# A change to a kernel

A Trainium2 kernel in raw Bass. Each change is traced through the code before it is run; then its result is given, and at the end why.

## The inputs

The reference program's inputs, by name, type and shape:

~~~text
L0_attn_x: float32 [4, 512, 128]
L0_attn_w_qkv: float32 [384, 128]
L0_attn_b_qkv: float32 [384]
L0_attn_w_out: float32 [128, 128]
L0_attn_b_out: float32 [128]
L0_ffn_Wg: float32 [128, 8]
L0_ffn_W1: float32 [8, 128, 256]
L0_ffn_b1: float32 [8, 256]
L0_ffn_W2: float32 [8, 256, 128]
L0_ffn_b2: float32 [8, 128]
L0_c: float32 [4, 128]
L0_wmod: float32 [128, 768]
L1_attn_Wq: float32 [128, 128]
L1_attn_Wk: float32 [128, 128]
L1_attn_Wv: float32 [128, 128]
L1_attn_Wo: float32 [128, 128]
L1_attn_bo: float32 [128]
L1_attn_betas: float32 [1, 4, 1, 1]
L1_attn_mem: float32 [4, 32, 32]
L1_attn_z: float32 [4, 32, 1]
L1_ffn_Wqkv: float32 [6, 128, 3072]
L1_ffn_q_scale: float32 [6, 64]
L1_ffn_k_scale: float32 [6, 64]
L1_ffn_Wo: float32 [6, 1024, 128]
L1_ffn_ln_g: float32 [6, 128]
L1_ffn_ln_b: float32 [6, 128]
L1_ffn_W1: float32 [6, 128, 682]
L1_ffn_b1: float32 [6, 682]
L1_ffn_W2: float32 [6, 341, 128]
L1_ffn_b2: float32 [6, 128]
L1_c: float32 [4, 128]
L1_wmod: float32 [128, 768]
~~~

## The kernel

This version passes the check below. Parts that the changes do not touch are left out, as marked.

~~~python
import math
from contextlib import ExitStack
import numpy as np
import concourse.bass as bass
from concourse import mybir
F32 = mybir.dt.float32
F32R = mybir.dt.float32r
BF16 = mybir.dt.bfloat16
ALU = mybir.AluOpType
ACT = mybir.ActivationFunctionType
AX = mybir.AxisListType
P = 128
B = 4
S = 512
T = S // P
EPS = 1e-5
BIG = -1e30
H0, D0 = 16, 8
NE, FH = 8, 256
H1, D1 = 4, 32
DEPTH, HL, DL, WIN = 6, 16, 64, 32
INNER = HL * DL
PAIRS = HL // 2
DI = int(P * 4 * 2 / 3)
CH = [(0, P), (P, P), (2 * P, DI - 2 * P)]
FFC = len(CH)
GW = 32
G = P // GW
PADH = 32
NMOD = 12
SA, CA, GA, SB, CB, GB = range(6)
# ... lines 32 to 51 left out
    sc = base[None, :] ** power[:, None]
    sc = np.concatenate([sc, sc], -1)
# ... lines 54 to 64 left out
    def __init__(self, eng, sem, base=0):
        self.eng, self.sem, self.base, self.n = eng, sem, base, 0
    def do(self, ins):
        self.mark(ins)
        self.settle()
    def mark(self, ins):
        ins.then_inc(self.sem, 1)
        self.n += 1
    def settle(self):
        self.eng.wait_ge(self.sem, self.base + self.n)
DVE_A = 64
def build(nc, ins, out):
    ctx = ExitStack()
    with ctx:
        def sb(name, shape, dt=F32):
            return ctx.enter_context(nc.sbuf_tensor(name, shape, dt))
        def here():
            return (nc.sbuf_base + 31) // 32 * 32
        def sem(name):
            return ctx.enter_context(nc.semaphore(name))
# ... lines 85 to 115 left out
        w2 = sb("w2", [P, FFC, P])
        qks = sb("qks", [P, 2, DEPTH + 1, DL])
        lcol = sb("lcol", [P, DEPTH, 9])
        lcur = sb("lcur", [P, 9])
        rtab = sb("rtab", [P, 4, T, DL])
        rnext = wT[:, :, :].rearrange("p (k a) (b d) -> p k (a b) d", k=4, b=2)
        XT = sb("XT", [P, B * S])
        YT = sb("YT", [P, B * S])
# ... lines 124 to 139 left out
        ARENA = 27504
        arena = sb("arena", [P, ARENA])
        class Area:
            def __init__(self):
                self.at = 0
            def take(self, *shape, part=P):
                n = int(np.prod(shape))
                v = arena[0:part, self.at:self.at + n]
                self.at += n
                assert self.at <= ARENA, self.at
                if len(shape) == 2:
                    v = v.rearrange("p (a b) -> p a b", b=shape[1])
                if len(shape) == 3:
                    v = v.rearrange("p (a b c) -> p a b c", b=shape[1], c=shape[2])
                return v
# ... lines 155 to 198 left out
        PT = a.take(PAIRS, P)
        oT = a.take(PAIRS, S)
        ge = a.take(FFC, S)
        fa = a.take(FFC, S)
        V2 = slab[:, 0:G * INNER].rearrange("p (b w f) -> p b w f", b=2, w=G)
        On = slab[:, G * INNER:(G + 1) * INNER]
        pj = ctx.enter_context(nc.psum_tensor("pj", [P, 2, S], F32))
        tr = ctx.enter_context(nc.psum_tensor("tr", [P, 2, S], F32))
        sc = ctx.enter_context(nc.psum_tensor("sc", [P, 2, S], F32))
        oo = ctx.enter_context(nc.psum_tensor("oo", [P, 2, S], F32))
        STACK = [pj[:, 0], pj[:, 1], tr[:, 0], tr[:, 1]]
        SBANK = [pj[:, 0], pj[:, 1], sc[:, 0]]
        TBANK = [tr[:, 0], tr[:, 1], sc[:, 1]]
# ... lines 212 to 241 left out
        wh_ok, wl_ok = (sem("wq_h"), sem("wk_h"), sem("wv_h")), (sem("wq_l"), sem("wk_l"), sem("wv_l"))
        pj_mm, sq_ev, rot_ev, ss_ok, qk_rdy, v_cp = (
            sem("pj_mm"), sem("sq_ev"), sem("rot_ev"), sem("ss_ok"), sem("qk_rdy"), sem("v_cp"))
        qk_tr, qk_cp, sc_mm, t_sub, e_exp, ri_ok = (
            sem("qk_tr"), sem("qk_cp"), sem("sc_mm"), sem("t_sub"), sem("e_exp"), sem("ri_ok"))
        e_tr, on_ok, on_tr = sem("e_tr"), sem("on_ok"), sem("on_tr")
        v2_in = (sem("v2_even"), sem("v2_odd"))
        pt_cp, o_mm, o_cp, wo_mm, y_att, xs_f = (
            sem("pt_cp"), sem("o_mm"), sem("o_cp"), sem("wo_mm"), sem("y_att"), sem("xs_f"))
        w1_mm, gelu_ev, ff_ev, w2_mm, y_ff = (
            sem("w1_mm"), sem("gelu_ev"), sem("ff_ev"), sem("w2_mm"), sem("y_ff"))
        lnb_in, lnb_var, lnb_rstd, lnb_norm, lnb_back, lnb_out = (
            sem("lnb_in"), sem("lnb_var"), sem("lnb_rstd"), sem("lnb_norm"), sem("lnb_back"), sem("lnb_out"))
        masked, tab_ok = sem("masked"), sem("tab_ok")
# ... lines 256 to 260 left out
        LNA = (ln_in, ln_var, ln_rstd, ln_norm, ln_back, ln_out, ln_bn, ln_ag)
        LNB = (lnb_in, lnb_var, lnb_rstd, lnb_norm, lnb_back, lnb_out, lnb_bn, lnb_ag)
        LNA_BANKS = [(tr[:, 0], tr[:, 1]) if i in (0, 7) else (sc[:, 1], oo[:, 1]) if i in (3, 4)
                     else (oo[:, 0], oo[:, 1]) for i in range(8)]
        LN_COLS = ((CA, SA), (CB, SB), (6 + CA, 6 + SA), (6 + CB, 6 + SB))
        FFB = (sc, tr, oo)
        LD_W = (ld_q, ld_k, ld_v)
        LNB_BANKS = (oo[:, 0], oo[:, 1])
        def wait(eng, s_, v_):
            if not (isinstance(v_, int) and v_ <= 0):
                eng.wait_ge(s_, v_)
        def apart(eng):
            eng.sem_inc(passed, 1)
        block = ctx.enter_context(nc.Block())
        N_CONST = []
        NB = DEPTH * B
        NTILE = NB * T
# ... lines 278 to 308 left out
            def load(dst, src, late=0):
                sp.dma_start(dst, src, allow_slow_non_contiguous=True).then_inc((ld_const, ld_late)[late], 16)
                N_CONST.append(late)
# ... lines 312 to 331 left out
            def load_x(b):
                sp.wait_ge(x_tr, b + 1)
                sp.dma_start(xtok, x_v[bass.ds(b, 1)].rearrange("a p t k -> (a p) t k")).then_inc(ld_x, 16)
# ... lines 335 to 361 left out
            def qkv_weights(l, k):
                wait(sp, pj_mm, (l * (T * B) - 1) * 6 + 2 + 2 * k)
                apart(sp)
                sp.dma_start(wqkv[:, k, :],
                             ins["L1_ffn_Wqkv"][bass.ds(l, 1), :, k * INNER:(k + 1) * INNER]
                             .rearrange("a k n -> (a k) n")).then_inc(LD_W[k], 16)
            def wo_weights(l):
                wait(sp, wo_mm, l * (2 * B))
                apart(sp)
                sp.dma_start(wo[:, :, :], w_v[bass.ds(l, 1)].rearrange("a k p n -> (a k) p n")
                             ).then_inc(ld_wo, 16)
            def ff_weights(l):
                wait(sp, w2_mm, l * B)
                apart(sp)
                sp.dma_start(w1[:, :], ins["L1_ffn_W1"][bass.ds(l, 1)].rearrange("a k n -> (a k) n")
                             ).then_inc(ld_ff, 16)
                for k, (o, n) in enumerate(CH):
                    sp.dma_start(w2[0:n, k, :],
                                 ins["L1_ffn_W2"][bass.ds(l, 1), o:o + n, :].rearrange("a k n -> (a k) n")
                                 ).then_inc(ld_ff, 16)
# ... lines 382 to 423 left out
        def places(p, k, u_):
            hb = p * 2 * (H0 + H1) + (2 * H0 * k + (H0, H1)[k] * u_)
            return (p * 2 + u_, hb, hb * T, p * 10 + (8 + u_ if k else 4 * u_), p * 4 + 2 * k + u_,
                    1 + u_ + 4 * k)
        @block.tensor
        def _(pe):
            def mm(o, l, r, start=True, stop=True, **k):
                return nc.tensor.matmul(o, l, r, start=start, stop=stop, **k)
            def tp(o, i):
                return nc.tensor.transpose(o, i, ident[0:i.shape[0], 0:i.shape[0]])
            def norm_in(sems, bank, src):
                for t in range(T):
                    last = tp(bank[:, t * P:(t + 1) * P], src[:, t * P:(t + 1) * P])
                last.then_inc(sems[0], 1)
            def norm_back(sems, bank, k):
                pe.wait_ge(sems[3], k + 1)
                for t in range(T):
                    last = tp(bank[:, t * P:(t + 1) * P], xn[:, t, :])
                last.then_inc(sems[4], 1)
            def ln_in_(i):
                norm_in(LNA, LNA_BANKS[i][0], xcur[:, i % 2, :])
            def ln_back_(p, i):
                norm_back(LNA, LNA_BANKS[i][1], p * 8 + i)
# ... lines 447 to 458 left out
            def attention(p, k, u_):
# ... lines 460 to 463 left out
                if k == 1:
                    mm(sc[:, 1], wT[:, wk, :], h_).then_inc(qk_mm, 1)
                for i in range(2 * G):
                    if i >= len(STACK):
                        pe.wait_ge(st_lo, ab * 2 * G + i - 3)
                    mm(STACK[i % 4], wst[:, k, i % 2, i // 2, :], h_).then_inc(st_mm, 1)
                    if i == 3:
                        for t in range(T):
# ... lines 472 to 482 left out
                def group_out(g):
                    pe.wait_ge(o_copied, gb + g + 1)
                    for t in range(T):
                        last = tp(oo[:, g % 2, t * P:(t + 1) * P], OTs[:, t * P:(t + 1) * P])
                    last.then_inc(o_tr, 1)
# ... lines 488 to 536 left out
                pe.wait_ge(of_ev, ab + 1)
                mm(pj[:, 0], wT[:, 4 * k + 3, :], oTs[:, :]).then_inc(prj, 1)
                pe.wait_ge(x_add, p * 6 + 4 * k + u_ + 1)
            def experts(p, u_):
# ... lines 541 to 546 left out
                def up(e):
                    for c in range(2):
                        if e >= 1:
                            pe.wait_ge(m_relu, (b * NE + e) * 2 - 1 + c)
                        mm(pj[:, c], mw1[:, e, c * P:(c + 1) * P], h_).then_inc(m_h, 1)
                def spread(e):
                    if e >= 2:
                        pe.wait_ge(m_sc, b * NE + e - 1)
                    for t in range(T):
                        w = rt[:, 11, t * NE + e:t * NE + e + 1].broadcast_to([P, P])
                        last = tp(tr[:, e % 2, t * P:(t + 1) * P], w)
                    last.then_inc(m_bc, 1)
                def down(e):
                    pe.wait_ge(m_sc, b * NE + e + 1)
                    for c in range(2):
                        last = mm(oo[:, 0], mw2[:, e, c, :], hsc[:, e % 2, c, :], start=False,
                                  stop=(e == NE - 1 and c == 1))
                    last.then_inc(m_y, 1)
# ... lines 565 to 584 left out
            with pe.Fori(0, B // 2) as p:
# ... lines 586 to 602 left out
                pe.wait_ge(y_in, p * 2 + 3)
            def project(g, t, c):
                if c < 2:
                    wait(pe, v_cp, g * 2 - 1 + c)
                else:
                    pe.wait_ge(rot_ev, g * 4 + c - 1)
                x_, w_ = slice(t * P, (t + 1) * P), slice(c % 2 * S, (c % 2 + 1) * S)
                k = c // 2
                mm(pj[:, c % 2], xs_hi[:, x_], w_hi[k][:, w_], stop=False)
                mm(pj[:, c % 2], xs_hi[:, x_], w_lo[:, k, w_], start=False, stop=False)
                mm(pj[:, c % 2], xs_lo[:, x_], w_hi[k][:, w_], start=False).then_inc(pj_mm, 1)
            def turn(g, t, j):
                pe.wait_ge(qk_rdy, g * 2 + j // 2 + 1)
                for u in range(4):
                    pr = 4 * (j % 2) + u
                    last = tp(tr[:, j % 2, u * P:(u + 1) * P], ra[:, t % 2, j // 2, pr * P:(pr + 1) * P])
                last.then_inc(qk_tr, 1)
            def turn_probs(g, j):
                for u in range(4):
                    pr = 4 * j + u
                    last = tp(tr[:, j, u * P:(u + 1) * P], Ex[:, 2 * pr:2 * pr + 2, :])
                last.then_inc(e_tr, 1)
            def turn_out(g, j):
                pe.wait_ge(on_ok, g + 1)
                for u in range(4):
                    pr = 4 * j + u
                    last = tp(tr[:, j, u * P:(u + 1) * P], On[:, pr * P:(pr + 1) * P])
                last.then_inc(on_tr, 1)
            def window_scores(g, t):
                pe.wait_ge(qk_cp, g * 4 + 4)
                pe.wait_ge(masked, g + 1)
                apart(pe)
                for pr in range(PAIRS):
                    for u in range(2):
                        d = slice(u * DL, (u + 1) * DL)
                        for w in range(G):
                            last = mm(sc[w * WIN:(w + 1) * WIN, u, pr * 2 * WIN:(pr + 1) * 2 * WIN],
                                      qT[d, pr, w * WIN:(w + 1) * WIN],
                                      kT[d, pr, t * P + w * WIN:t * P + (w + 2) * WIN],
                                      start=False, stop=True, skip_group_check=True)
                last.then_inc(sc_mm, 1)
            def values(n, g, t):
                pe.wait_ge(pt_cp, g * 2 + 2)
                pe.wait_ge(v2_in[t % 2], (n * 20 + 10 * (t // 2) + 10) * 16 if t % 2 else
                           (n * 18 + 10 * (t // 2) + 8) * 16)
                wait(pe, on_ok, g)
                apart(pe)
                for pr in range(PAIRS):
                    for u in range(2):
                        d = slice(u * DL, (u + 1) * DL)
                        for w in range(G):
                            q = slice(w * WIN, (w + 1) * WIN)
                            last = mm(oo[q, u, pr * DL:(pr + 1) * DL], PT[d, pr, q],
                                      V2[d, t % 2, w, pr * DL:(pr + 1) * DL], skip_group_check=True)
                last.then_inc(o_mm, 1)
            def ff_up(m, k):
                o, w = CH[k]
                mm(FFB[k][0:w, 0], w1[:, DI + o:DI + o + w], hB)
                mm(FFB[k][0:w, 1], w1[:, o:o + w], hB).then_inc(w1_mm, 1)
            def slot(s_):
                l, b, t, n, g = s_.l, s_.b, s_.t, s_.n, s_.g
                new, c_, d_, m1, m2 = s_.new, s_.c_, s_.d_, s_.m1, s_.m2
                n2, t2 = (n, t - 2) if t >= 2 else (n - 1, t + 2)
                tiles = g - 2 if new or b == 0 and t < 3 else NTILE
                def values_():
                    if t == 0 and m1 is not None:
                        pe.wait_ge(lnb_out, m1)
                        pe.wait_ge(y_att, m1 * 2 + 1)
                    if t == 3 and m1 is not None:
                        pe.wait_ge(lnb_norm, m1 + 1)
                    values(n2, g - 2, t2)
                def turn_probs_():
                    pe.wait_ge(e_exp, g - 1)
                    for j in range(2):
                        if c_:
                            pe.wait_ge(qk_cp, g * 4 - 4 + j + 1)
                        else:
                            pe.wait_ge(o_cp, g * 2 - 6 + j + 1)
                        turn_probs(g - 2, j)
                def turn_q():
                    for j in range(2):
                        if isinstance(g, int) and g == 2:
                            pe.wait_ge(qk_cp, 2 + j + 1)
                        wait(pe, o_cp, g * 2 - 6 + j + 1)
                        turn(g - 1, t - 1, j)
                def turn_k():
                    for j in range(2):
                        if d_:
                            pe.wait_ge(pt_cp, g * 2 - 4 + j + 1)
                        else:
                            pe.wait_ge(qk_cp, g * 4 - 4 + j + 1)
                        turn(g - 1, t - 1, 2 + j)
                def out_():
                    for j in range(2):
                        if c_:
                            pe.wait_ge(qk_cp, g * 4 - 4 + 2 + j + 1)
                        else:
                            pe.wait_ge(pt_cp, g * 2 - 4 + j + 1)
                        if t == 0 and m2 is not None:
                            pe.wait_ge(ff_ev, m2 * FFC + 2)
                        turn_out(g - 2, j)
                def wo_half(m, i):
                    pe.wait_ge(o_cp, (m * T + 2 + 2 * i) * 2)
                    half = slice(i * (S // 2), (i + 1) * (S // 2))
                    for p_ in range(PAIRS):
                        last = mm((oo, sc)[i][:, 0, half], wo[:, p_, :], oT[:, p_, half], start=(p_ == 0),
                                  stop=(p_ == PAIRS - 1))
                    if i == 1:
                        last = mm(sc[:, 0, 0:S // 2], w_hi[0][:, 0:P], xs_hi[:, 0:S // 2], start=False,
                                  skip_group_check=True)
                    last.then_inc(wo_mm, 1)
                if new:
                    if b == 0 and t == 0:
                        pe.wait_ge(wl_ok[0], l + 1)
                    if t < 2:
                        pe.wait_ge(xs_l, n * 2 + t + 1)
                    project(g, t, 0)
                    project(g, t, 1)
                if c_:
                    turn_q()
                if t == 0 and m2 is not None:
                    pe.wait_ge(t_sub, g - 1 if c_ else NTILE)
                    pe.wait_ge(lnb_out, m2 + 1)
                    if b == 2:
                        pe.wait_ge(ld_ff, s_.l2 * 64 + 64)
                    ff_up(m2, 0)
                if t in (1, 2) and (m1, m2)[t % 2] is not None:
                    pe.wait_ge(t_sub, g - 1 if c_ else NTILE)
                if t == 1 and m2 is not None:
                    for k, (o, w) in enumerate(CH):
                        pe.wait_ge(ff_ev, m2 * FFC + 3)
                        last = mm(sc[:, 0], w2[0:w, k, :], fa[0:w, k, :], start=(k == 0), stop=(k == FFC - 1))
                    last.then_inc(w2_mm, 1)
                if t == 2 and m1 is not None:
                    wo_half(m1, 1)
                if d_:
                    turn_probs_()
                if new:
                    if b == 0 and t == 0:
                        pe.wait_ge(wl_ok[1], l + 1)
                    project(g, t, 2)
                if d_:
                    values_()
                if c_:
                    turn_k()
                if new:
                    project(g, t, 3)
                if t == 0 and m2 is not None:
                    if c_:
                        pe.wait_ge(qk_cp, g * 4)
                    ff_up(m2, 1)
                if c_:
                    window_scores(g - 1, (t - 1) % T)
                if new:
                    if b == 0 and t == 0:
                        pe.wait_ge(wl_ok[2], l + 1)
                    project(g, t, 4)
                if t == 3 and m1 is not None:
                    pe.wait_ge(on_ok, g - 1 if d_ else NTILE)
                    norm_back(LNB, LNB_BANKS[1], m1)
                if t == 0 and m2 is not None:
                    pe.wait_ge(on_ok, g - 1 if d_ else NTILE)
                    ff_up(m2, 2)
                if d_:
                    out_()
                if t == 2 and m1 is not None:
                    pe.wait_ge(xs_f, m1 + 1)
                    pe.wait_ge(on_ok, g - 1 if d_ else NTILE)
                    norm_in(LNB, LNB_BANKS[0], xsF)
                if new:
                    project(g, t, 5)
                if new and t == 3:
                    if b == 0:
                        pe.wait_ge(ld_wo, l * 16 + 16)
                    pe.wait_ge(on_ok, g - 1)
                    wo_half(n, 0)
            for u in range(2):
                mm(sc[:, u], ident[:, :], YT[:, 0:S])
            run_slots(pe, slot)
            pe.wait_ge(y_ff, NB + 1)
            with pe.Fori(0, B) as b:
                pe.wait_ge(x_fin, b + 1)
# ... lines 785 to 789 left out
        def _(ve):
            v = nc.vector
            def ln_stats(sems, bank, k):
                ve.wait_ge(sems[0], k + 1)
                for t in range(T):
                    last = v.bn_stats(stats[:, t, :], bank[:, t * P:(t + 1) * P])
                last.then_inc(sems[6], 1)
                ve.wait_ge(sems[6], k + 1)
                apart(ve)
                for t in range(T):
                    last = v.bn_aggr(mv[:, t, :], stats[:, t, :])
                last.then_inc(sems[7], 1)
                ve.wait_ge(sems[7], k + 1)
                v.tensor_scalar(rstd[:, :], mv[:, :, 1], EPS, None, ALU.add).then_inc(sems[1], 1)
            def ln_apply(sems, bank, k):
                ve.wait_ge(sems[2], k + 1)
                for t in range(T):
                    last = v.tensor_scalar(xn[:, t, :], bank[:, t * P:(t + 1) * P], mv[:, t, 0:1],
                                           rstd[:, t:t + 1], ALU.subtract, ALU.mult)
                last.then_inc(sems[3], 1)
            def ln_first(p, i):
                ln_stats(LNA, LNA_BANKS[i][0], p * 8 + i)
            def ln_second(p, i):
                ln_apply(LNA, LNA_BANKS[i][0], p * 8 + i)
# ... lines 814 to 855 left out
            def attention(p, k, u_, ch):
# ... lines 857 to 862 left out
                def low(i):
                    g_, j = i // 2, i % 2
                    q = slice((j + 1) * GW, (j + 2) * GW)
                    dst = (Qst, Kst)[j][q, g_, :]
                    ve.wait_ge(st_hi, ab * 2 * G + i + 1)
                    v.scalar_tensor_tensor(out=dst, in0=STACK[i % 4][q], scalar=bst[q, k, j, g_:g_ + 1],
                                           in1=dst, op0=ALU.add, op1=ALU.subtract).then_inc(st_lo, 1)
                for i in range(5):
                    low(i)
# ... lines 872 to 882 left out
                if k == 1:
# ... lines 884 to 886 left out
                    v.scalar_tensor_tensor(out=sqT, in0=qTs, scalar=0.0, in1=eq_, op0=ALU.max,
                                           op1=ALU.add).then_inc(elu_s, 1)
                    ve.wait_ge(mem_mm, b + 1)
                    for t in range(T):
# ... lines 891 to 903 left out
                def group_out(g):
                    ve.wait_ge(o_tr, gb + g + 1)
                    ch.do(v.reciprocal(rinv[:, 4 * g:4 * g + 4, :], rsum[:, 4 * g:4 * g + 4, :]))
                    o = Otok.rearrange("p t (h d) -> p t h d", d=d)[:, :, 4 * g:4 * g + 4, :]
                    i_ = oo[:, g % 2].rearrange("p (t h d) -> p t h d", t=T, d=PADH)[:, :, :, 0:d]
                    for t in range(T):
                        last = v.tensor_tensor(o[:, t], i_[:, t], rinv[:, 4 * g:4 * g + 4, t].unsqueeze(2)
                                               .broadcast_to([P, 4, d]), ALU.mult)
                    last.then_inc(o_tok, 1)
# ... lines 913 to 940 left out
                if k == 1:
# ... lines 942 to 946 left out
                    ch.do(ins_)
                    v.tensor_tensor(Otok, Otok, Am, ALU.add).then_inc(mixed, 1)
                ve.wait_ge(prj, ab + 1)
                g_ = 6 * k + GA
                ch.do(v.tensor_scalar(tmp[:, :], pj[:, 0], bout[:, k:k + 1], mcur[:, u_, g_:g_ + 1],
                                      ALU.add, ALU.mult))
                v.tensor_tensor(xc, xc, tmp[:, :], ALU.add).then_inc(x_add, 1)
                if k == 1:
                    ve.wait_ge(x_add, p * 6 + 5 + u_)
                    ch.do(v.tensor_copy(XT[:, bass.ds(b * S, S)], xc))
            def experts(p, u_, ch):
                b, li = p * 2 + u_, 3 + u_
                xc = xcur[:, u_, :]
                R = [rt[:, k].rearrange("p (t e) -> p t e", e=NE) for k in range(12)]
                def wide(k):
                    return rs4[:, k].unsqueeze(2).broadcast_to([P, T, NE])
# ... lines 963 to 970 left out
                def pick(src, m, eq, key, first, s):
                    ch.do(v.tensor_reduce(rs4[:, m], R[src], AX.X, ALU.max))
                    ch.do(v.tensor_tensor(R[eq], R[src], wide(m), ALU.is_equal))
                    ch.do(v.tensor_tensor(R[key], R[eq], rev[:, :, :], ALU.mult))
                    ch.do(v.tensor_reduce(rs4[:, s], R[key], AX.X, ALU.max))
                    ch.do(v.tensor_tensor(R[first], rev[:, :, :], wide(s), ALU.is_equal))
# ... lines 977 to 985 left out
                ve.wait_ge(s_tr, b + 1)
                v.tensor_copy(sT[0:NE, :], sc[0:NE, 0, :]).then_inc(s_ev, 1)
                for e in range(NE):
                    if e == 2:
# ... lines 990 to 1000 left out
                ch.do(v.tensor_scalar(tmp[:, :], oo[:, 0], mcur[:, u_, GB:GB + 1], None, ALU.mult))
                v.tensor_tensor(xc, xc, tmp[:, :], ALU.add).then_inc(x_add, 1)
            with ve.Fori(0, B // 2) as p:
                ch = Chain(ve, dve_c, p * DVE_A + dve_setup)
# ... lines 1005 to 1007 left out
                for u_ in range(2):
                    ve.wait_ge(x_tr, p * 2 + u_ + 2)
                    v.tensor_copy(xcur[:, u_, :], tr[:, u_]).then_inc(x_in, 1)
                ln_first(p, 0)
                ln_second(p, 0)
# ... lines 1013 to 1036 left out
            def lengths(g, c):
                k, hf = c // 2, c % 2
                v.tensor_reduce(ss[:, k, hf * PAIRS:(hf + 1) * PAIRS, 0],
                                sq[:, c % 2].rearrange("p (h d) -> p h d", d=DL), AX.X, ALU.add
                                ).then_inc(ss_ok, 1)
            def clamp(g, k):
                ve.wait_ge(ss_ok, g * 4 + 2 * k + 2)
                wait(ve, qk_rdy, g * 2 - 2 + k + 1)
                apart(ve)
                v.tensor_reduce(rr[:, k, :], ss[:, k, :, :], AX.X, ALU.max).then_inc(r_ok, 1)
            def soft1(g):
                ve.wait_ge(sc_mm, g + 1)
                s_v = sc[:, :, :].rearrange("p u (a b) -> p (u a) b", b=2 * WIN)
                v.tensor_reduce(mx, s_v, AX.X, ALU.max).then_inc(mx_ok, 1)
                ve.wait_ge(mx_ok, g + 1)
                v.tensor_tensor(Tm.rearrange("p (a u) b -> p u a b", u=2),
                                sc[:, :, :].rearrange("p u (a b) -> p u a b", b=2 * WIN),
                                mx.rearrange("p (u a) -> p u a", u=2).unsqueeze(3)
                                .broadcast_to([P, 2, PAIRS, 2 * WIN]), ALU.subtract).then_inc(t_sub, 1)
            def soft2(g):
                ve.wait_ge(e_exp, g + 1)
                v.tensor_reduce(sm, Ex, AX.X, ALU.add).then_inc(sm_ok, 1)
                ve.wait_ge(sm_ok, g + 1)
                v.reciprocal(ri, sm).then_inc(ri_ok, 1)
            def weighted(g):
                ve.wait_ge(ri_ok, g + 1)
                wait(ve, on_tr, g * 2)
                ve.wait_ge(o_mm, g + 1)
                apart(ve)
                v.tensor_tensor(On.rearrange("p (a u d) -> p u a d", u=2, d=DL),
                                oo[:, :, :].rearrange("p u (a d) -> p u a d", d=DL),
                                ri.rearrange("p (a u) -> p u a", u=2).unsqueeze(3)
                                .broadcast_to([P, 2, PAIRS, DL]), ALU.mult).then_inc(on_ok, 1)
            def weights_low(l, k):
                ve.wait_ge(wh_ok[k], l + 1)
                v.tensor_tensor(w_lo[:, k, :], wqkv[:, k, :], w_hi[k][:, :], ALU.subtract).then_inc(wl_ok[k], 1)
            def tables(l):
                wait(ve, tab_ok, l * 2)
# ... lines 1075 to 1085 left out
            def ff_gate(m, k):
                w = CH[k][1]
                ve.wait_ge(gelu_ev, m * FFC + k + 1)
                v.scalar_tensor_tensor(out=fa[0:w, k, :], in0=FFB[k][0:w, 1], scalar=lcur[0:w, 3 + k:4 + k],
                                       in1=ge[0:w, k, :], op0=ALU.add, op1=ALU.mult).then_inc(ff_ev, 1)
            def slot(s_):
                l, b, t, n, g = s_.l, s_.b, s_.t, s_.n, s_.g
                new, c_, d_, m1, m2 = s_.new, s_.c_, s_.d_, s_.m1, s_.m2
                def add_attention(i):
                    half = YT[:, s_.y1 + i * (S // 2):s_.y1 + (i + 1) * (S // 2)]
                    ve.wait_ge(wo_mm, m1 * 2 + i + 1)
                    apart(ve)
                    v.tensor_tensor(half, (oo, sc)[i][:, 0, i * (S // 2):(i + 1) * (S // 2)], half, ALU.add
                                    ).then_inc(y_att, 1)
                if new:
                    if b == 0 and t == 0:
                        ve.wait_ge(tab_ok, l * 2 + 1)
                    wait(ve, qk_tr, g * 4 - 8 + 2)
                    rotate(g, t, 0)
                    lengths(g, 0)
                if t == 3 and m1 is not None:
                    ln_apply(LNB, LNB_BANKS[0], m1)
                if new:
                    rotate(g, t, 1)
                    lengths(g, 1)
                    clamp(g, 0)
                if t == 0 and m1 is not None:
                    add_attention(0)
                if t == 1 and m2 is not None:
                    y = YT[:, s_.y2:s_.y2 + S]
                    ve.wait_ge(w2_mm, m2 + 1)
                    apart(ve)
                    v.scalar_tensor_tensor(out=y, in0=sc[:, 0], scalar=lcur[:, 2:3], in1=y,
                                           op0=ALU.add, op1=ALU.add).then_inc(y_ff, 1)
                if t == 2 and m1 is not None:
                    add_attention(1)
                if d_:
                    soft2(g - 2)
                if new:
                    if b == 0 and t == 0:
                        ve.wait_ge(tab_ok, l * 2 + 2)
                    wait(ve, qk_tr, g * 4 - 8 + 4)
                    rotate(g, t, 2)
                    lengths(g, 2)
                if t == 0 and m2 is not None:
                    ff_gate(m2, 0)
                if new and b == 0 and t == 0:
                    weights_low(l, 2)
                if d_:
                    weighted(g - 2)
                if new:
                    rotate(g, t, 3)
                    lengths(g, 3)
                    clamp(g, 1)
                if t == 0 and m2 is not None:
                    ff_gate(m2, 1)
                if c_:
                    soft1(g - 1)
                if t == 0 and m2 is not None:
                    ff_gate(m2, 2)
                if t == 2 and m1 is not None:
                    ln_stats(LNB, LNB_BANKS[0], m1)
                if new and b == 1 and t == 2:
                    tables(l + 1)
                if s_.ahead is not None and b == B - 1 and t == T - 1:
                    weights_low(l + 1, 1)
            ve.sem_inc(y_ff, 1)
            ve.wait_ge(zeroed, 10)
            tables(0)
            weights_low(0, 1)
            run_slots(ve, slot)
            ve.wait_ge(y_ff, NB + 1)
            def finish(b):
                ch = Chain(ve, dve_c, b * 2 + dve_setup + B // 2 * DVE_A)
                wait(ve, f_tr, b)
                ch.do(v.tensor_copy(mcur[:, 0:1, :], modT[:, bass.ds(b, 1), :]))
                ch.do(v.tensor_scalar(tmp[:, :], YT[:, bass.ds(b * S, S)], mcur[:, 0, 6 + GB:7 + GB], None,
                                      ALU.mult))
                v.tensor_tensor(xcur[:, 0, :], XT[:, bass.ds(b * S, S)], tmp[:, :], ALU.add).then_inc(x_fin, 1)
                ve.wait_ge(f_tr, b + 1)
                wait(ve, st_out, b * 16)
                v.tensor_copy(xn[:, :, :], tr[:, 0].rearrange("p (a b) -> p a b", b=P)).then_inc(f_cp, 1)
            finish(0)
            with ve.Fori(1, B) as b:
                finish(b)
        @block.scalar
        def _(ac):
            def act(o, i, f, **k):
                return nc.scalar.activation(o, i, f, **k)
# ... lines 1175 to 1177 left out
            def ln_finish(sems, bank, k, scale, bias, dst):
                ac.wait_ge(sems[4], k + 1)
                act(dst, bank, ACT.Identity, scale=scale, bias=bias).then_inc(sems[5], 1)
            def norm_end(p, i):
                c_, s_ = LN_COLS[i // 2]
                u_ = i % 2
                k_ = dict(scale=mcur[:, u_, c_:c_ + 1], bias=mcur[:, u_, s_:s_ + 1])
                if i < 6:
                    ln_finish(LNA, LNA_BANKS[i][1], p * 8 + i, dst=hT[:, u_, :], **k_)
                else:
                    ac.wait_ge(ln_back, p * 8 + i + 1)
                    apart(ac)
                    act(YT[:, bass.ds(p * (2 * S) + u_ * S, S)], LNA_BANKS[i][1], ACT.Identity, **k_
                        ).then_inc(y_in, 1)
            def attention(p, k, u_):
                nh = (H0, H1)[k]
                b, hb, sbs, gb, ab, li = places(p, k, u_)
                if k == 1:
                    ac.wait_ge(qk_mm, b + 1)
                    act(qTs, sc[:, 1], ACT.Copy).then_inc(qk_ev, 1)
                for i in range(2 * G):
                    g_, j = i // 2, i % 2
# ... lines 1200 to 1205 left out
                def group_out(g):
                    ac.wait_ge(pv_done, hb + 4 * g + 4)
                    if g >= 1:
                        ac.wait_ge(o_tr, gb + g)
                    act(OTs, oo[:, g % 2], ACT.Copy).then_inc(o_copied, 1)
# ... lines 1211 to 1235 left out
                ac.wait_ge(of_tr, ab + 1)
                act(oTs, tr[:, 0], ACT.Copy).then_inc(of_ev, 1)
            ac.sem_inc(y_in, 1)
            def experts(p, u_):
# ... lines 1240 to 1265 left out
            def shifted(dst, y, lo, hi):
                act(dst[0:hp, lo:hi], y[0:hp, lo:hi], ACT.Copy)
                a_ = max(lo, 1)
                return act(dst[hp:P, a_:hi], y[hp:P, a_ - 1:hi - 1], ACT.Copy)
            def weights_high(l, k):
                ac.wait_ge(LD_W[k], l * 16 + 16)
                apart(ac)
                act(w_hi[k][:, :], wqkv[:, k, :], ACT.Copy).then_inc(wh_ok[k], 1)
            def table(g, l, k):
                ac.wait_ge(tabs, l + 1)
                apart(ac)
                wait(ac, rot_ev, g * 4 - 2 + 2 * k)
                apart(ac)
                act(rtab[:, 2 * k:2 * k + 2], rnext[:, 2 * k:2 * k + 2], ACT.Copy).then_inc(tab_ok, 1)
            def square(g, c):
                ac.wait_ge(pj_mm, g * 6 + c + 1)
                act(sq[:, c % 2], pj[:, c % 2], ACT.Square).then_inc(sq_ev, 1)
            def copy_v(g, t, c):
                ac.wait_ge(pj_mm, g * 6 + c + 5)
                act(Vt[:, t, :].rearrange("p (u a d) -> p a u d", u=2, d=DL)[:, 4 * c:4 * c + 4],
                    pj[:, c].rearrange("p (a u d) -> p a u d", u=2, d=DL), ACT.Copy).then_inc(v_cp, 1)
            def take_qk_part(g, t, j):
                ac.wait_ge(qk_tr, g * 4 + j + 1)
                src = tr[:, j % 2].rearrange("p (a b) -> p a b", b=P)
                pr = slice(4 * (j % 2), 4 * (j % 2) + 4)
                dst = qT[:, pr, :] if j < 2 else kT[:, pr, WIN + t * P:WIN + (t + 1) * P]
                act(dst, src, ACT.Copy).then_inc(qk_cp, 1)
            def mask(g, t):
                wait(ac, t_sub, g)
                apart(ac)
                act(sc[:, :, :].rearrange("p u (a b) -> p (u a) b", b=2 * WIN),
                    wmask[:, 1 if t == 0 else 0, :].unsqueeze(1).broadcast_to([P, HL, 2 * WIN]), ACT.Copy
                    ).then_inc(masked, 1)
            def take_probs(g, j):
                ac.wait_ge(e_tr, g * 2 + j + 1)
                if j == 0:
                    wait(ac, o_mm, g)
                act(PT[:, 4 * j:4 * j + 4, :], tr[:, j].rearrange("p (a b) -> p a b", b=P), ACT.Copy
                    ).then_inc(pt_cp, 1)
            def take_out(g, t, j):
                ac.wait_ge(on_tr, g * 2 + j + 1)
                act(oT[:, 4 * j:4 * j + 4, t * P:(t + 1) * P], tr[:, j].rearrange("p (a b) -> p a b", b=P),
                    ACT.Copy).then_inc(o_cp, 1)
            def gelu(m, k):
                w = CH[k][1]
                ac.wait_ge(w1_mm, m * FFC + k + 1)
                act(ge[0:w, k, :], FFB[k][0:w, 0], ACT.Gelu, bias=lcur[0:w, 6 + k:7 + k]).then_inc(gelu_ev, 1)
            def slot(s_):
                l, b, t, n, g = s_.l, s_.b, s_.t, s_.n, s_.g
                new, c_, d_, m1, m2 = s_.new, s_.c_, s_.d_, s_.m1, s_.m2
                g2, t2 = g - 2, (t - 2) % T
                def out_():
                    if t == 2:
                        wait(ac, wo_mm, n * 2 - 1)
                    if t == 0:
                        wait(ac, wo_mm, n * 2 - 2)
                    for j in range(2):
                        take_out(g2, t2, j)
                def exp_():
                    ac.wait_ge(t_sub, g)
                    wait(ac, e_tr, g * 2 - 2)
                    wait(ac, sm_ok, g - 1)
                    apart(ac)
                    act(Ex, Tm, ACT.Exp, scale=8.0).then_inc(e_exp, 1)
# ... lines 1330 to 1336 left out
                    take_qk_part(g - 1, (t - 1) % T, 1)
                if new and t == 0:
                    wait(ac, pj_mm, n * (6 * T))
                    apart(ac)
                    shifted(xs_hi, YT[:, s_.y0:s_.y0 + S], P, S).then_inc(xs_h, 1)
                if d_:
                    take_probs(g2, 0)
                    take_probs(g2, 1)
                if new:
                    ac.wait_ge(ss_ok, g * 4 + 1)
                    square(g, 2)
                if c_ and t != 0:
                    if t == 1 and m2 is not None:
                        ac.wait_ge(y_ff, m2 + 2)
                    if t == 2 and m1 is not None:
                        ac.wait_ge(y_att, m1 * 2 + 2)
                    mask(g - 1, t - 1)
                if t == 0 and m2 is not None:
                    gelu(m2, 0)
                if new and s_.later and b == 0 and t == 0:
                    weights_high(l, 2)
                if c_:
                    take_qk_part(g - 1, (t - 1) % T, 2)
                    take_qk_part(g - 1, (t - 1) % T, 3)
                if c_ and t == 0:
                    if m2 is not None:
                        ac.wait_ge(ff_ev, m2 * FFC + 1)
                    mask(g - 1, T - 1)
                if new:
# ... lines 1366 to 1369 left out
                if t == 2 and m1 is not None:
                    ac.wait_ge(y_att, m1 * 2 + 2)
                    apart(ac)
                    shifted(xsF, YT[:, s_.y1:s_.y1 + S], 0, S).then_inc(xs_f, 1)
                    wait(ac, y_ff, n)
                    apart(ac)
                    act(lcur[:, :].unsqueeze(1), lcol[:, bass.ds(s_.l1, 1), :], ACT.Copy).then_inc(lc_ok, 1)
                if s_.ahead is not None and t == 3:
                    if b == B - 1:
                        table(g + 1, l + 1, 0)
                        weights_high(l + 1, 0)
                    if not (isinstance(l, int) and l == 0 and b < B - 1):
                        ac.wait_ge(y_ff, n + 1 - B + 2)
                    ac.wait_ge(pj_mm, n * (6 * T) + 6)
                    apart(ac)
                    shifted(xs_hi, YT[:, s_.ahead:s_.ahead + S], 0, P).then_inc(xs_h, 1)
                if new:
                    wait(ac, o_mm, g - T + 2)
                    copy_v(g, t, 0)
                if t == 0 and m2 is not None:
# ... lines 1390 to 1405 left out
            weights_high(0, 0)
            shifted(xs_hi, YT[:, 0:S], 0, P).then_inc(xs_h, 1)
            weights_high(0, 1)
            weights_high(0, 2)
            run_slots(ac, slot)
        @block.gpsimd
        def _(gp):
# ... lines 1413 to 1419 left out
            def power(sems, k):
                gp.wait_ge(sems[1], k + 1)
                p_.tensor_tensor(rstd[:, :], rstd[:, :], half_neg[:, 0:T], ALU.pow).then_inc(sems[2], 1)
            def mask_heads(p, u_):
                b, hb, sbs, gb, ab, li = places(p, 0, u_)
                for h in range(H0):
                    if h == 2:
                        power(LNA, p * 8 + li)
                    g_ = h // (H0 // G)
                    gp.wait_ge(st_lo, ab * 2 * G + 2 * g_ + 1)
                    if h >= 2:
                        gp.wait_ge(scores, (hb + h - 1) * T)
                    apart(gp)
                    p_.tensor_scalar(Qm[:, h % 2, :], Qst[:, g_, :], hm[:, h % (H0 // G):h % (H0 // G) + 1],
                                     1.0, ALU.mult, ALU.mult).then_inc(q_masked, 1)
# ... lines 1435 to 1445 left out
            def normed(g, t, k, m=None):
                gp.wait_ge(rot_ev, g * 4 + 2 * k + 2)
                r_ = ra[:, t % 2, k, :]
                p_.tensor_tensor(r_, r_, rb[:, k, :], ALU.add).then_inc(sum_ok, 1)
                gp.wait_ge(r_ok, g * 2 + k + 1)
                p_.tensor_tensor(rr[:, k, :], rr[:, k, :], half_neg[:, 0:HL], ALU.pow).then_inc(pow_ok, 1)
# ... lines 1452 to 1458 left out
            def low_half(k, y, lo, hi):
                gp.wait_ge(xs_h, k)
                apart(gp)
                hp = P // 2
                p_.tensor_tensor(xs_lo[0:hp, lo:hi], y[0:hp, lo:hi], xs_hi[0:hp, lo:hi], ALU.subtract
                                 ).then_inc(xs_m, 1)
                gp.wait_ge(xs_m, k)
                a_ = max(lo, 1)
                p_.tensor_tensor(xs_lo[hp:P, a_:hi], y[hp:P, a_ - 1:hi - 1], xs_hi[hp:P, a_:hi], ALU.subtract
                                 ).then_inc(xs_l, 1)
                gp.wait_ge(xs_l, k)
                apart(gp)
            def weights_low(l, k):
                gp.wait_ge(wh_ok[k], l + 1)
                p_.tensor_tensor(w_lo[:, k, :], wqkv[:, k, :], w_hi[k][:, :], ALU.subtract).then_inc(wl_ok[k], 1)
            def slot(s_):
                l, b, t, n, g = s_.l, s_.b, s_.t, s_.n, s_.g
                if not s_.new and t == 2 and s_.m1 is not None:
                    power(LNB, s_.m1)
                if s_.new:
# ... lines 1479 to 1482 left out
                    if s_.ahead is not None and t == 3:
                        gp.wait_ge(qk_rdy, g * 2 + 1)
                        if b == B - 1:
                            weights_low(l + 1, 0)
                            gp.wait_ge(wl_ok[0], l + 2)
                        low_half(n * 2 + 3, YT[:, s_.ahead:s_.ahead + S], 0, P)
                    normed(g, t, 1, s_.m1 if t == 2 else None)
            weights_low(0, 0)
            gp.wait_ge(wl_ok[0], 1)
            low_half(1, YT[:, 0:S], 0, P)
            run_slots(gp, slot)
_INS = ['L0_attn_x', 'L0_attn_w_qkv', 'L0_attn_b_qkv', 'L0_attn_w_out', 'L0_attn_b_out', 'L0_ffn_Wg',
# ... lines 1495 to 1498 left out
def kernel(**inputs):
# ... lines 1500 to 1503 left out
    for name, a in [(n, inputs[n]) for n in _INS] + list(shape_constants().items()):
        a = np.ascontiguousarray(a)
        arrays[f"in_{name}"] = a
        aps[name] = nc.dram_tensor(f"in_{name}", a.shape, mybir.dt.from_np(a.dtype), kind="ExternalInput").ap()
    out = nc.dram_tensor("out_x", (B, S, P), F32, kind="ExternalOutput").ap()
# ... lines 1509 to 1512 left out
~~~

## The check

Each version is built for the chip and then run in the instruction-level simulator with its race detector on. The run must end, and the outputs must be finite and agree with the reference within bounds. A version can fail by a data race, a semaphore race, a deadlock, NaN or inf, wrong values, a read of memory that it has not written, or a refusal by the build. The simulator fills memory that was never written with NaN and refuses most reads of bytes that still belong to an earlier tile. The race detector takes semaphore waits and drains, with what follows from them, as order. Queue order serves between TensorE's matmuls and transposes, except in the row-tile case below; on another engine it does not order a compute instruction's write after an earlier compute instruction's read, whatever the distance. It also counts as data races, when nothing orders them, two engines on one PSUM bank and 32-partition quadrant, reads included; two matmuls from different row tiles of one tiling mode into one bank and quadrant; and two Pool instructions in which different Q7 cores both read or both write the same 16 partitions, the cores being counted from each operand's start partition. A wait on an engine's compute instruction covers its earlier compute instructions. Most reads of SBUF or PSUM bytes last written under another tensor's name are refused, padding included.

## Change 1, to the kernel above

~~~diff
--- before.py
+++ after.py
@@ -628,11 +628,12 @@
                     pr = 4 * j + u
                     last = tp(tr[:, j, u * P:(u + 1) * P], On[:, pr * P:(pr + 1) * P])
                 last.then_inc(on_tr, 1)
-            def window_scores(g, t):
-                pe.wait_ge(qk_cp, g * 4 + 4)
-                pe.wait_ge(masked, g + 1)
+            def window_scores(g, t, i):
+                pe.wait_ge(qk_cp, g * 4 + 3 + i)
+                if i == 0:
+                    pe.wait_ge(masked, g + 1)
                 apart(pe)
-                for pr in range(PAIRS):
+                for pr in range(4 * i, 4 * i + 4):
                     for u in range(2):
                         d = slice(u * DL, (u + 1) * DL)
                         for w in range(G):
@@ -640,21 +641,23 @@
                                       qT[d, pr, w * WIN:(w + 1) * WIN],
                                       kT[d, pr, t * P + w * WIN:t * P + (w + 2) * WIN],
                                       start=False, stop=True, skip_group_check=True)
-                last.then_inc(sc_mm, 1)
-            def values(n, g, t):
-                pe.wait_ge(pt_cp, g * 2 + 2)
+                if i == 1:
+                    last.then_inc(sc_mm, 1)
+            def values(n, g, t, i):
+                pe.wait_ge(pt_cp, g * 2 + 1 + i)
                 pe.wait_ge(v2_in[t % 2], (n * 20 + 10 * (t // 2) + 10) * 16 if t % 2 else
                            (n * 18 + 10 * (t // 2) + 8) * 16)
                 wait(pe, on_ok, g)
                 apart(pe)
-                for pr in range(PAIRS):
+                for pr in range(4 * i, 4 * i + 4):
                     for u in range(2):
                         d = slice(u * DL, (u + 1) * DL)
                         for w in range(G):
                             q = slice(w * WIN, (w + 1) * WIN)
                             last = mm(oo[q, u, pr * DL:(pr + 1) * DL], PT[d, pr, q],
                                       V2[d, t % 2, w, pr * DL:(pr + 1) * DL], skip_group_check=True)
-                last.then_inc(o_mm, 1)
+                if i == 1:
+                    last.then_inc(o_mm, 1)
             def ff_up(m, k):
                 o, w = CH[k]
                 mm(FFB[k][0:w, 0], w1[:, DI + o:DI + o + w], hB)
@@ -664,13 +667,13 @@
                 new, c_, d_, m1, m2 = s_.new, s_.c_, s_.d_, s_.m1, s_.m2
                 n2, t2 = (n, t - 2) if t >= 2 else (n - 1, t + 2)
                 tiles = g - 2 if new or b == 0 and t < 3 else NTILE
-                def values_():
-                    if t == 0 and m1 is not None:
+                def values_(i):
+                    if i == 0 and t == 0 and m1 is not None:
                         pe.wait_ge(lnb_out, m1)
                         pe.wait_ge(y_att, m1 * 2 + 1)
-                    if t == 3 and m1 is not None:
+                    if i == 0 and t == 3 and m1 is not None:
                         pe.wait_ge(lnb_norm, m1 + 1)
-                    values(n2, g - 2, t2)
+                    values(n2, g - 2, t2, i)
                 def turn_probs_():
                     pe.wait_ge(e_exp, g - 1)
                     for j in range(2):
@@ -700,6 +703,8 @@
                             pe.wait_ge(pt_cp, g * 2 - 4 + j + 1)
                         if t == 0 and m2 is not None:
                             pe.wait_ge(ff_ev, m2 * FFC + 2)
+                        if t == 1 and j == 1 and m2 is not None:
+                            pe.wait_ge(y_ff, m2 + 2)
                         turn_out(g - 2, j)
                 def wo_half(m, i):
                     pe.wait_ge(o_cp, (m * T + 2 + 2 * i) * 2)
@@ -711,6 +716,16 @@
                         last = mm(sc[:, 0, 0:S // 2], w_hi[0][:, 0:P], xs_hi[:, 0:S // 2], start=False,
                                   skip_group_check=True)
                     last.then_inc(wo_mm, 1)
+                def ff_down(m):
+                    for k, (o, w) in enumerate(CH):
+                        pe.wait_ge(ff_ev, m * FFC + 3)
+                        last = mm(tr[:, 1], w2[0:w, k, :], fa[0:w, k, :], start=(k == 0), stop=(k == FFC - 1))
+                    last.then_inc(w2_mm, 1)
+                def value_part(c):
+                    if new:
+                        if b == 0 and t == 0 and c == 4:
+                            pe.wait_ge(wl_ok[2], l + 1)
+                        project(g, t, c)
                 if new:
                     if b == 0 and t == 0:
                         pe.wait_ge(wl_ok[0], l + 1)
@@ -726,14 +741,8 @@
                     if b == 2:
                         pe.wait_ge(ld_ff, s_.l2 * 64 + 64)
                     ff_up(m2, 0)
-                if t in (1, 2) and (m1, m2)[t % 2] is not None:
+                if t == 2 and m1 is not None:
                     pe.wait_ge(t_sub, g - 1 if c_ else NTILE)
-                if t == 1 and m2 is not None:
-                    for k, (o, w) in enumerate(CH):
-                        pe.wait_ge(ff_ev, m2 * FFC + 3)
-                        last = mm(sc[:, 0], w2[0:w, k, :], fa[0:w, k, :], start=(k == 0), stop=(k == FFC - 1))
-                    last.then_inc(w2_mm, 1)
-                if t == 2 and m1 is not None:
                     wo_half(m1, 1)
                 if d_:
                     turn_probs_()
@@ -742,29 +751,40 @@
                         pe.wait_ge(wl_ok[1], l + 1)
                     project(g, t, 2)
                 if d_:
-                    values_()
+                    values_(0)
                 if c_:
                     turn_k()
+                if t in (2, 3) and d_:
+                    values_(1)
                 if new:
                     project(g, t, 3)
+                if t in (2, 3):
+                    value_part(4)
+                elif d_:
+                    values_(1)
                 if t == 0 and m2 is not None:
                     if c_:
                         pe.wait_ge(qk_cp, g * 4)
                     ff_up(m2, 1)
+                if t == 1 and m2 is not None:
+                    pe.wait_ge(qk_cp, g * 4 if c_ else NTILE * 4)
+                    ff_down(m2)
                 if c_:
-                    window_scores(g - 1, (t - 1) % T)
-                if new:
-                    if b == 0 and t == 0:
-                        pe.wait_ge(wl_ok[2], l + 1)
-                    project(g, t, 4)
+                    window_scores(g - 1, (t - 1) % T, 0)
+                if t in (0, 1):
+                    value_part(4)
+                if t != 0 and d_:
+                    out_()
+                if c_:
+                    window_scores(g - 1, (t - 1) % T, 1)
+                if t == 0 and m2 is not None:
+                    pe.wait_ge(on_ok, g - 1 if d_ else NTILE)
+                    ff_up(m2, 2)
+                if t == 0 and d_:
+                    out_()
                 if t == 3 and m1 is not None:
                     pe.wait_ge(on_ok, g - 1 if d_ else NTILE)
                     norm_back(LNB, LNB_BANKS[1], m1)
-                if t == 0 and m2 is not None:
-                    pe.wait_ge(on_ok, g - 1 if d_ else NTILE)
-                    ff_up(m2, 2)
-                if d_:
-                    out_()
                 if t == 2 and m1 is not None:
                     pe.wait_ge(xs_f, m1 + 1)
                     pe.wait_ge(on_ok, g - 1 if d_ else NTILE)
@@ -1111,12 +1131,6 @@
                     clamp(g, 0)
                 if t == 0 and m1 is not None:
                     add_attention(0)
-                if t == 1 and m2 is not None:
-                    y = YT[:, s_.y2:s_.y2 + S]
-                    ve.wait_ge(w2_mm, m2 + 1)
-                    apart(ve)
-                    v.scalar_tensor_tensor(out=y, in0=sc[:, 0], scalar=lcur[:, 2:3], in1=y,
-                                           op0=ALU.add, op1=ALU.add).then_inc(y_ff, 1)
                 if t == 2 and m1 is not None:
                     add_attention(1)
                 if d_:
@@ -1139,6 +1153,12 @@
                     clamp(g, 1)
                 if t == 0 and m2 is not None:
                     ff_gate(m2, 1)
+                if t == 1 and m2 is not None:
+                    y = YT[:, s_.y2:s_.y2 + S]
+                    ve.wait_ge(w2_mm, m2 + 1)
+                    apart(ve)
+                    v.scalar_tensor_tensor(out=y, in0=tr[:, 1], scalar=lcur[:, 2:3], in1=y,
+                                           op0=ALU.add, op1=ALU.add).then_inc(y_ff, 1)
                 if c_:
                     soft1(g - 1)
                 if t == 0 and m2 is not None:
@@ -1346,8 +1366,6 @@
                     ac.wait_ge(ss_ok, g * 4 + 1)
                     square(g, 2)
                 if c_ and t != 0:
-                    if t == 1 and m2 is not None:
-                        ac.wait_ge(y_ff, m2 + 2)
                     if t == 2 and m1 is not None:
                         ac.wait_ge(y_att, m1 * 2 + 2)
                     mask(g - 1, t - 1)
~~~

### Trace

**1. Hunks in order.**
- `window_scores(g,t,i)`: pairs 4i..4i+3; waits `qk_cp` g*4+3+i; `masked` at i=0; `sc_mm` at i=1. Banks sc0, sc1.
- `values(n,g,t,i)`: pairs 4i..4i+3; waits `pt_cp` g*2+1+i; `o_mm` at i=1. Banks oo0, oo1.
- `values_(i)`: the m1 waits only at i=0.
- `out_`: at t=1, j=1, waits `y_ff` m2+2.
- `ff_down` now writes tr[:,1], not sc[:,0]; `value_part` wraps project 4.
- The t=1 `t_sub` wait and the early w2 block go; wo_half(m1,1) stays.
- PE slot order: split halves, project 4 before scores at t=2,3, out_ between score halves at t≠0, norm_back after out_.
- DVE: `y_ff` add moves after clamp(g,1) and reads tr[:,1].
- ACT: mask at t=1 loses its `y_ff` wait.

**2. Do the half counts match the copies?** `take_qk_part(g,..,j)` increments `qk_cp` to 4g+j+1. j=0,1 fill qT; j=2 fills kT pairs 0..3, count 4g+3; j=3 fills pairs 4..7, count 4g+4. For g=0: 3 and 4; for tile 10: 43 and 44. `take_probs` j fills PT pairs 4j..4j+3 at `pt_cp` 2g+j+1, against the wait g*2+1+i. Both match.
WAR: the next qT copy waits `qk_tr` from a later PE transpose, and PT is rewritten after `wait(ac, o_mm, g)`, which the second half alone raises. Closed.

**3. Who touches sc and oo between halves?** DVE soft1 waits `sc_mm` g+1, after half 1. ACT's next mask waits `t_sub`. Between score halves PE runs project 4 (pj0), turn_out (tr) and, at t≠0, nothing on sc. At t=0, ff_up(m2,2) (oo) follows half 1.
Between value halves come turn_k (tr) and perhaps project 3 (pj1). `weighted` reads oo after `o_mm`. ws and values write bank u from row half u, so each bank keeps one row tile. Closed.

**4. Written bits of sc.** Scores use `start=False` over the mask, so every column's bit must be set. The removed ff_down used to set sc0 again. The Trainium skill's PSUM page says a matmul sets the bits of the columns it writes and, transposes of 1- or 2-byte elements apart, only a first matmul clears the bank's. Setup `mm(sc[:, u], ident...)` sets both banks; ff_up(m2,0) with w=128 starts over 512 columns and sets them all; wo_half(m,1) clears sc0 and sets 256..511, then `mm(sc[:, 0, 0:S // 2], ..., start=False)` sets 0..255. No column stays clear. Values use default start and never accumulate, so two halves in one bank lose nothing.

**5. ff_down in tr[:,1]: earlier readers.** At t=1 with c_, turn_k j=1 wrote tr[:,1], and ACT part 3 of tile g-1 reads it, giving `qk_cp` 4g. PE waits `qk_cp, g * 4` before ff_down. Probabilities in tr1 were read before that by take_probs: values_(1) waits both `pt_cp` counts and precedes ff_down on PE.
Tail slot NTILE+1 has d_ without c_, if the flags mean tile g-1 and g-2: `qk_cp` NTILE*4 is met by then, and values_(1) covers take_probs. For the last block with no d_, tr was used by ff_up(m2,1); `ff_ev` m*3+3 covers both the gelu and the gate reads. Closed.

**6. tr[:,1]: later writers.** The DVE add reads tr1 after `w2_mm`. The next PE write there is turn_out j=1, held by `y_ff` m2+2. The initial `ve.sem_inc(y_ff, 1)` makes block 0's add count 2, so m2+2 is right. turn_out j=0 uses tr0, another bank. After the last block `pe.wait_ge(y_ff, NB + 1)` holds the final transposes. The DVE operand set is one PSUM input plus SBUF YT and lcur: legal. The three w2 matmuls fill 512 columns, one bank, first with start.

**7. Deadlock at t=1?** DVE reaches the add after weighted (needs values_(1), before ff_down), rotate 3 (project 3, before ff_down) and clamp. ff_down needs `ff_ev` from slot t=0 and ACT parts 2,3, which follow square(g,2) and mask(g-1,0); that mask waits `t_sub` g-1 from the previous slot. PE turn_out j=1 waits the add; soft1, which needs half 1 behind out_, follows the add on DVE. No cycle on printed lines.
Could ACT's take_out come before square(g,3), blocking rotate 3? Its call is left out, as is rotate. The left-out lines start inside `if new:` right after the q/k parts, where square 3 may stand, but this cannot be shown.

**8. Deadlock elsewhere.** t=2,3: project 4 waits `rot_ev` 4g+3, DVE rotate 2, which precedes weighted; values_(1) already issued. Copies of mask and parts do not need project 4 first. out_ waits weighted, which precedes soft1 on DVE.
t=0: project 4 between the halves needs rotate 2 and, at b=0, `wl_ok[2]`, which DVE raises before soft1. ff_gate(1) needs gelu 1, which needs ff_up 1: issued before half 1. ff_up 2 and out_ keep their order, with `ff_ev` +2 from gate 1 before soft1.
t=3: norm_back moves behind out_ and half 1; those need ACT parts and mask printed earlier than the left-out lines, and DVE weighted, already needed by `on_ok` g-1. Projects still run 0..5, so `pj_mm` thresholds hold.

**9. Waits removed.** ACT mask at t=1 waited for the sc0 read by the add; that read is now on tr1, and the mask's remaining conflict, soft1, is held by `wait(ac, t_sub, g)`. The removed PE `t_sub` guarded sc0 likewise. lcur is rewritten at t=2 after `wait(ac, y_ff, n)`; at batch n, m2=n-2, so the add gives exactly n. The ahead copy of YT waits `y_ff` n+1-B+2 on its own. norm_back's oo1 write still waits `on_ok`, and the next values_(0) keeps its `lnb_out` and `y_att` waits.

**10. Weighing.** No printed line leaves an access unordered. The riskiest new access is ff_down on tr[:,1], closed by `qk_cp, g * 4` before it and by `y_ff, m2 + 2` before turn_out j=1. The residual doubt is the unseen ACT order at t=1, where a hang could arise. The forecast is a pass.

Verdict before the run: it passes the check (chance of passing: 83 in 100).

### Result

The version failed with a data race.

~~~text
PsumBankConflict: PSUM bank conflict (core 0): PE WRITE(oo) and the earlier DVE READ(oo) both use PSUM bank 7, partitions 0-31, and nothing orders them: the earlier instruction is DVE instruction #3773 and engine PE is only synchronized with DVE instructions through #3772.
Prior Instruction I-15959 : DVE TensorScalarPtr wait:S[gelu_ev]>=69 out=[dt.float32@arena_set+26512:[[27504, 85], [1, 512]]] in=[dt.float32@oo_set+512:[[1024, 85], [1, 512]], dt.float32@lcur_set+5:[[9, 85], [1, 1]], dt.float32@arena_set+24976:[[27504, 85], [1, 512]]] op0=AluOpType.add reverse0=False op1=AluOpType.mult reverse1=False apply_transpose=False is_tensor_scalar_addr=False is_scalar_tensor_tensor=True is_tensor_tensor_scan=False negate_second_output=False  update:S[ff_ev]++1
Current Instruction I-11481 :  PE Matmult out=[dt.float32@oo_set+512:[[1024, 32], [1, 64]]] in=[dt.float32@slab_set+329728:[[5120, 64], [1, 64]], dt.float32@arena_set+1779088:[[27504, 64], [1, 32]]] start_tensor_calc=True stop_tensor_calc=True tile_size=(64, 32) tile_position=(64, 0) 
~~~

## Trying a fix

The message puts a PE matmul writing `oo[q, 1, 0:64]`, the u=1, pair 0 start of `values_(0)`, against an unordered DVE read of bank oo1. The read carries `gelu_ev` 69 = 22*3+3, 85 rows and lcur column 5, so it is `ff_gate(22, 2)` of a t=0 slot. The old w2 block waited `ff_ev, m * FFC + 3` at t=1 before `values_`; `ff_down` moved that wait behind both halves. Where `new` holds, `project(g, t, 2)` waits on `rot_ev`, likely raised by a later DVE rotate. In tail slot NTILE+1 only `e_exp` remains, which reaches back to `soft1`, the instruction in front of gate 2. The repair can supply `ff_ev` m2*FFC+3 before the first half. Placing it in `values_` leaves `ff_down` late. The printed sc, tr and LNB handovers keep their own waits.

~~~diff
--- before.py
+++ after.py
@@ -672,4 +672,6 @@
                         pe.wait_ge(lnb_out, m1)
                         pe.wait_ge(y_att, m1 * 2 + 1)
+                    if i == 0 and t == 1 and m2 is not None:
+                        pe.wait_ge(ff_ev, m2 * FFC + 3)
                     if i == 0 and t == 3 and m1 is not None:
                         pe.wait_ge(lnb_norm, m1 + 1)
~~~

The third `ff_ev` of block m2 follows gate 2's read of oo1 and, through `gelu_ev`, the ACT read of oo0, so both banks are free before either half. No cycle should arise: the gate needs `ff_up(m2, 2)` and `soft1` of the previous slot, both issued earlier, and the passing kernel waited for the same count earlier in the slot. No count changes. The remaining doubt is a second fault hidden by this one, or the ACT order in left-out lines. Chance of passing: 88 in 100.

The patched version passed the check.

The run confirms that the `ff_ev` wait closes the reported race and brings no hang; the patched version was not run on a chip. It cures the fault. "only `e_exp` remains" is loose on DVE order: `wait(pe, on_ok, g)` also stands, but reaches an earlier `weighted`. The `rot_ev` remark rests on the left-out `rotate`. The missing order between gate 2 and the first value half, which the wait supplies, is the fault itself; the wait could also stand before `turn_probs_()`.

## Why change 1 failed

The rule that decides the case, one PSUM bank and quadrant for two engines, is the check's. The passing kernel kept it through the wait at the head of its w2 block, which preceded `values_()`. The Trainium skill's PSUM page makes overlapping access a real collision, with wrong reads, and the write could also overwrite unread data. A chip run: not run.

The trace in hindsight. Step 9, "Waits removed", listed the removed `t_sub` and `y_ff` waits but not the `ff_ev` wait that left the front of the t=1 slot. It then closed with "the next values_(0) keeps its `lnb_out` and `y_att` waits", which cover only t=0. Step 3 went wrong on the same bank: it named `weighted` as the reader of oo and placed `ff_up(m2,2)`, but never followed `ff_gate(m2, 2)`, which reads that output, into the next slot.

Step 5 did quote `ff_ev` m*3+3 as covering the gate reads, but only for the tr write of `ff_down`, now behind the value halves. Listing DVE's t=0 order against what `values_(0)` waits for in a slot with `d_` and no `new` would have shown the gap. Step 10's "No printed line leaves an access unordered" is therefore false. Step 7's residual fear of a hang at t=1 did not materialise; the patched version, with the same order, passes.

To carry over. When a block that begins with a semaphore wait is moved later on its engine's queue, check each instruction it used to precede for accesses that this wait also ordered. Repeat the check for the tail slots, where the waits of skipped work are missing.
